# A change to a kernel

A Trainium2 kernel in raw Bass. Each change is traced through the code before it is run; then its result is given, and at the end why.

## The inputs

From the reference program:

~~~python
kernel_name = 'mk_gnn_ffn_d1_gnn_r8_162dd4'
~~~

The reference program's inputs, by name, type and shape:

~~~text
x: float32 [1250, 768]
src: int32 [21250]
dst: int32 [21250]
L0_gnn_W1: float32 [768, 2048]
L0_gnn_att_src1: float32 [4, 512]
L0_gnn_att_dst1: float32 [4, 512]
L0_gnn_b1: float32 [2048]
L0_gnn_W2: float32 [2048, 768]
L0_gnn_att_src2: float32 [1, 768]
L0_gnn_att_dst2: float32 [1, 768]
L0_gnn_b2: float32 [768]
L0_ffn_Wr: float32 [768, 8]
L0_ffn_w1: float32 [8, 768, 384]
L0_ffn_w3: float32 [8, 768, 384]
L0_ffn_w2: float32 [8, 384, 768]
L0_ffn_s1: float32 [768, 384]
L0_ffn_s3: float32 [768, 384]
L0_ffn_s2: float32 [384, 768]
~~~

## The kernel

This version passes the check below. Parts that the changes do not touch are left out, as marked.

~~~python
from contextlib import ExitStack
import numpy as np
import concourse.bass as bass
from concourse import mybir
ALU = mybir.AluOpType
ACT = mybir.ActivationFunctionType
AX = mybir.AxisListType
F32 = mybir.dt.float32
F16 = mybir.dt.float16
BF16 = mybir.dt.bfloat16
I32 = mybir.dt.int32
U32 = mybir.dt.uint32
# ... lines 13 to 18 left out
def build(nc, x, src, dst, W1, as1, ad1, b1, W2, as2, ad2, b2, Wr, w1, w3, w2, s1, s3, s2, out):
    N, D = x.shape
    NE = src.shape[0]
    H, C = as1.shape
# ... lines 23 to 25 left out
    KD = D // 128
# ... lines 27 to 42 left out
    NB = len(DB)
# ... lines 44 to 90 left out
    XTR = at(o, [128, 3, 2, KD, T], F16); o += 9024
    W1S = at(o, [128, KD, 2, C], F16); o += 12288
# ... lines 93 to 106 left out
    W1F = at(o_ct, [128, KD, C], F32)
# ... lines 108 to 125 left out
    X2T = at(o_e, [128, 2, KD, N], F16)
# ... lines 127 to 141 left out
    XGT = [at(o_e + b * 9408, [128, 2, KD, SLOTS], F16) for b in range(2)]
# ... lines 143 to 182 left out
    WRS = small([128, KD, 2, E], F16)
    WRG = small([128, KD, E], F32)
# ... lines 185 to 215 left out
    XTD = dram("xt_d", [NT, 128, 2 * KD * T], F16)
# ... lines 217 to 223 left out
    with ctx:
# ... lines 225 to 298 left out
        s_y2 = sem("y_exp")
        s_y3 = sem("y_elu")
        s_y5 = sem("h1_hi")
        s_y6 = sem("h1_lo")
        s_h1s = [sem(f"h1_stored{b}") for b in range(2)]
        s_a2 = sem("al2_part_done")
        s_a2r = sem("al2_rows_kept_then_scaled")
        s_a2c = sem("al2_columns_done")
        s_vs = sem("v2_split")
        s_w2g = [sem(f"w2_in_slot{b}") for b in range(3)]
        s_w2h = sem("w2_hi")
        s_w2l = sem("w2_lo")
        s_ht = [sem(f"h1_loaded{b}") for b in range(4)]
        s_pj2 = sem("projection2_done")
        s_h2h = sem("h2_hi")
        s_h2l = sem("h2_lo")
        s_xr = [sem(f"x_residual_loaded{j}") for j in range(NT)]
        s_xb = sem("x_plus_bias")
        s_at2 = sem("attention2_done")
        s_x2 = sem("x2_made")
        s_xn2 = sem("x2_normalised")
        s_xns = [sem(f"xn2_stored{b}") for b in range(2)]
        s_x2t = sem("x2_transposed")
        s_x2h = sem("x2T_hi")
        s_x2lo = sem("x2T_lo")
        s_wrl = sem("router_loaded")
        s_lg = sem("logits_done")
        s_lgm = sem("logits_shifted")
        s_pe = sem("probs_exp")
        s_wg = [sem(f"ffn_weights_loaded{q}") for q in range(3)]
        s_wgh = sem("ffn_weights_hi")
        s_wgl = sem("ffn_weights_lo")
        s_gdn = sem("gate_done")
        s_udn = sem("up_done")
        s_sg = sem("silu_made")
        s_gx = sem("gate_times_up")
        s_ah = sem("act_hi")
        s_alo = sem("act_lo")
        s_s3 = sem("scores_split")
        s_s3t = sem("scores_transposed")
        s_s3c = sem("scores_rows_made")
        s_sd3 = sem("shared_down_done")
        s_sdc = sem("shared_copied")
        s_sdr = sem("shared_added")
        s_rr = sem("rank_rows_done")
        s_rk = sem("rank_rows_used")
        s_ind = sem("slots_onehot_made")
        s_tk = sem("token_table_done")
        s_tok = sem("token_table_made")
        s_xg = [sem(f"rows_gathered{b}") for b in range(XGN)]
        s_xgt = sem("rows_transposed")
        s_xgh = sem("rows_hi")
        s_xgl = sem("rows_lo")
        s_ed = sem("expert_down_done")
        s_yo = sem("expert_rows_made")
        s_tkf = sem("slot_numbers_made")
        s_wsl = sem("slot_weights_made")
        s_ysc = [sem(f"expert_rows_added_to_out{b}") for b in range(4)]
        s_fin = sem("x2_and_shared_stored")
        block = ctx.enter_context(nc.Block())
        def w1_use(h, k):
            return KD * (h - 1) + k
        def w1_in(h, k):
            if h == 0:
                return W1F[:, k, :], s_wst[0], 16
            u = w1_use(h, k)
            return WST[:, u % 2, 0:C], s_wst[u % 2], 16 * (u // 2 + 1 + (1 - u % 2))
        def step(h, b, i):
            return NT * (NB * h + b) + i
        def ht_use(j):
            return (HT[0], s_ht[0], 16) if j == 0 else (HT[1 + (j - 1) % 3], s_ht[1 + (j - 1) % 3], 16 * (1 + (j - 1) // 3))
        def x_tile(h, q):
            return (Q0 + q) % NT if h == 0 else q
        def x_use(h, q):
            return Q0 + NT * h + q
        def max_row(h):
            return ROWM[:, :] if 0 < h < H else ROW[:, 0, :]
        def bank2(j):
            return (0, 2, 6)[j % 3]
        def mask_use(h, j):
# ... lines 379 to 395 stand in the diff
                return range(g - NG + W2_EARLY, g - NG + W2_EARLY + 1)
            if h == H:
                return range(W2_EARLY, NCH)
            return range(0)
        HALF = 2304
        ROWS = (slice(0, 112), slice(112, T))
        def ffn_weights(n):
            if n == 0:
                return s1, s3, s2
            return w1[n - 1], w3[n - 1], w2[n - 1]
        @block.sync
        def _(sp):
            sp.dma_start(ED[:, 0], src.rearrange("(a q p) -> q a p", a=2, p=T)).then_inc(s_edges, 16)
            sp.dma_start(ED[:, 1], dst.rearrange("(a q p) -> q a p", a=2, p=T)).then_inc(s_edges, 16)
            for n, (a, b) in enumerate(PIECES):
                for r in ROWS:
                    sp.dma_start(XA[r, a:b, :], x[T * a:T * b, :].rearrange("(i p) d -> p i d", p=T)[r]
                                 ).then_inc(s_x[n], 16)
            sp.dma_start(W1F[:, :, :], W1[:, 0:C].rearrange("(k p) c -> p k c", p=128)).then_inc(s_wst[0], 16)
            with nc.allow_non_contiguous_dma(reason="one small column load"):
                sp.dma_start(b1c[:, :], b1.rearrange("(c p) -> p c", p=128)).then_inc(s_bias, 16)
            def load_w(u, view):
                sp.wait_ge(s_wl, KD + max(u - 1, 0))
                sp.dma_start(WST[:, u % 2, :], view).then_inc(s_wst[u % 2], 16)
            def load_al(h):
                if h:
                    sp.wait_ge(s_hl, NT * h)
                for r in ROWS:
                    n = r.stop - r.start
                    sp.dma_start(AR1[r, 0, :], as1[h:h + 1, :].to_broadcast([n, C])).then_inc(s_arep, 16)
                    sp.dma_start(AR1[r, 1, :], ad1[h:h + 1, :].to_broadcast([n, C])).then_inc(s_arep, 16)
            def load_w1_rows(h, ks):
                for k in ks:
                    load_w(w1_use(h, k), W1[128 * k:128 * k + 128, C * h:C * h + C])
            def store_xt(i):
                sp.wait_ge(s_xtl, i + 1)
                sp.dma_start(XTD[i], XTR[:, i % 3].rearrange("p a k n -> p (a k n)")).then_inc(s_xts[i % 3], 16)
            def slot_uses(v):
                return 16 * (v // 3 + 1)
            def load_xt(h, q):
                v = x_use(h, q)
                i = x_tile(h, q)
                if v - 3 < NT:
                    sp.wait_ge(s_xts[v % 3], slot_uses(v - 3))
                sp.wait_ge(s_proj, v - 3 - Q0 + 1)
                if h == 0:
                    sp.wait_ge(s_xts[i % 3], slot_uses(i))
                sp.dma_start(XTR[:, v % 3].rearrange("p a k n -> p (a k n)"), XTD[i]).then_inc(s_xts[v % 3], 16)
            def load_v2(ch):
                if ch >= 3:
                    sp.wait_ge(s_vp, 2 * (ch - 2))
                sp.dma_start(WV[ch % 3][:, :], W2[128 * ch:128 * ch + 128, :]).then_inc(s_w2g[ch % 3], 16)
            load_al(0)
            for i in range(NT):
                store_xt(i)
            sp.wait_ge(s_xT, NT)
            sp.dma_start(A2R[:, 0, :], as2.to_broadcast([128, D])).then_inc(s_a2v, 16)
            sp.dma_start(A2R[:, 1, :], ad2.to_broadcast([128, D])).then_inc(s_a2v, 16)
            for ch in range(3):
                load_v2(ch)
            for q in range(3, NT):
                load_xt(0, q)
            load_w1_rows(1, range(2))
            for ch in range(3, 8):
                load_v2(ch)
            load_al(1)
            def chain_row(h):
                sp.wait_ge(s_alc, h + 1)
                sp.dma_start(ALD[h], TR[0:NT, :]).then_inc(s_ald, 16)
                sp.wait_ge(s_ald, 16 * (h + 1))
                if h:
                    sp.wait_ge(s_mu, NT * h)
                if h == H:
                    sp.wait_ge(s_p1, NT * NB * H)
                    sp.wait_ge(s_p2, NT * NB * H)
                for r in ROWS:
                    sp.dma_start(max_row(h)[r, :], ALD[h:h + 1].rearrange("o a n -> o (a n)"
                                                                          ).to_broadcast([r.stop - r.start, N])
                                 ).then_inc(s_row, 16)
            def load_masks(h, t):
                u = (NT // 2) * (h - 1) + t
                if u < 2:
                    sp.wait_ge(s_mu, NT)
                else:
                    sp.wait_ge(s_mu, NT * (1 + (u - 2) // (NT // 2)) + 2 * ((u - 2) % (NT // 2)) + 2)
                for r in ROWS:
                    sp.dma_start(MSKL[u % 2][r, :, :],
                                 MSKD[2 * t:2 * t + 2].rearrange("j p n -> p j n")[r]).then_inc(s_ml[u % 2], 16)
            def chain_shift(h):
                sp.wait_ge(s_aac, h + 1)
                sp.dma_start(AAD[h], TR[:, :]).then_inc(s_aad, 16)
                sp.wait_ge(s_aad, 16 * (h + 1))
                if h:
                    sp.wait_ge(s_p1, NT * NB * h)
                    sp.wait_ge(s_p2, NT * NB * h)
                for r in ROWS:
                    sp.dma_start(ROW[r, :, :].rearrange("p a n -> p (a n)"),
                                 AAD[h:h + 1].rearrange("o a n -> o (a n)").to_broadcast([r.stop - r.start, 2 * N])
                                 ).then_inc(s_rows, 16)
            def store_h1(k):
                h, b = divmod(k, NB)
                j0, nj = TB[b].start, len(TB[b])
                sp.wait_ge(s_y6, CH * (k + 1))
                for part in range(2):
                    sp.dma_start(H1D[j0:j0 + nj, :, part, CH * h:CH * h + CH, :].rearrange("j p c n -> p j (c n)"),
                                 H1O[k % 2][:, part, 0:nj, :, :].rearrange("p j c n -> p j (c n)")
                                 ).then_inc(s_h1s[k % 2], 16)
            chain_row(0)
            load_w1_rows(1, range(2, KD))
            for i in range(3):
                load_xt(1, i)
            for ch in range(8, NCH):
                load_v2(ch)
            for j in range(NT):
                sp.wait_ge(s_mm, j + 1)
                for r in ROWS:
                    sp.dma_start(MSKD[j, r], MSK[r, j % 2, :]).then_inc(s_ms[j % 2], 16)
            for i in range(3, 6):
                load_xt(1, i)
            chain_shift(0)
            for i in range(6, NT):
                load_xt(1, i)
            for b in range(2):
                sp.wait_ge(s_ms[b], 32 * (NT // 2))
            def load_w2(ch):
                if ch == 0:
                    sp.wait_ge(s_mu, NT * H)
                if ch >= 3:
                    sp.wait_ge(s_w2l, ch - 2)
                u = NCH + ch
                sp.dma_start(W2G[u % 3][:, :], W2[128 * ch:128 * ch + 128, :]).then_inc(s_w2g[u % 3], 16)
            for h in range(H):
                if h + 1 < H:
                    if h:
                        store_h1(NB * h - 1)
                        for i in range(3, NT):
                            load_xt(h + 1, i)
                    else:
                        for t in range(2):
                            load_masks(1, t)
                    chain_row(h + 1)
                    load_masks(h + 1, 2)
                    if h + 2 < H:
                        load_al(h + 2)
                        load_w1_rows(h + 2, range(2))
                    load_masks(h + 1, 3)
                    load_masks(h + 1, 4)
                    if h + 2 < H:
                        load_w1_rows(h + 2, range(2, KD))
                    store_h1(NB * h)
                    chain_shift(h + 1)
                    if h + 2 < H:
                        for t in range(2):
                            load_masks(h + 2, t)
                    else:
                        sp.dma_start(WRG[:, :, :], Wr.rearrange("(k p) e -> p k e", p=128)).then_inc(s_wrl, 16)
                        for ch in range(3):
                            load_w2(ch)
                    if h + 2 < H:
                        for i in range(3):
                            load_xt(h + 2, i)
                    store_h1(NB * h + 1)
                else:
                    store_h1(NB * h - 1)
                    store_h1(NB * h)
                    for ch in range(3, 6):
                        load_w2(ch)
            def load_ht(j):
                place, arrived, value = ht_use(j)
                if j == 0:
                    sp.wait_ge(s_h1s[(NB * H - 3) % 2], 32 * ((NB * H - 3) // 2 + 1))
                    sp.wait_ge(s_h1s[(NB * H - 4) % 2], 32 * ((NB * H - 4) // 2 + 1))
                    sp.wait_ge(s_p6, NT * NB * H)
                elif j == 1:
                    sp.wait_ge(s_a2, NB * H - 1)
                    sp.wait_ge(s_h1s[(NB * H - 2) % 2], 32 * ((NB * H - 2) // 2 + 1))
                elif j == 2:
                    sp.wait_ge(s_a2, NB * H)
                    sp.wait_ge(s_h1s[(NB * H - 1) % 2], 32 * ((NB * H - 1) // 2 + 1))
                elif j >= 4:
                    sp.wait_ge(s_pj2, j - 2)
                sp.dma_start(place[:, :, :, :].rearrange("p a c n -> p (a c n)"),
                             H1D[j].rearrange("p a c n -> p (a c n)")).then_inc(arrived, 16)
            load_ht(0)
            for ch in range(6, 8):
                load_w2(ch)
            store_h1(NB * H - 2)
            for ch in range(8, 11):
                load_w2(ch)
            load_ht(1)
            load_w2(11)
            store_h1(NB * H - 1)
            for ch in range(12, NCH):
                load_w2(ch)
            load_ht(2)
            sp.wait_ge(s_w2l, NCH)
            for t in range(2):
                load_masks(H, t)
            chain_row(H)
            load_ht(3)
            for t in range(2, 5):
                load_masks(H, t)
            load_ht(4)
            chain_shift(H)
            for j in range(5, NT):
                load_ht(j)
            sp.wait_ge(s_pj2, NT)
            for r in ROWS:
                sp.dma_start(B2R[r, :], b2.rearrange("(o d) -> o d", o=1).to_broadcast([r.stop - r.start, D])
                             ).then_inc(s_bias, 16)
            for j in range(NT):
                for r in ROWS:
                    sp.dma_start(X2[r, j, :], x[T * j:T * j + T, :][r]).then_inc(s_xr[j], 16)
            sp.wait_ge(s_p4, NT * NB * (H + 1))
            def weight_part(n, q):
                w = ffn_weights(n)[q]
                place = WG0 if n == 0 and q < 2 else WG
                sp.dma_start(place[:, HALF * q:HALF * q + HALF].rearrange("p (k i) -> p k i", i=w.shape[1]),
                             w.rearrange("(k p) i -> p k i", p=128)).then_inc(s_wg[q], 16)
            weight_part(0, 0)
            weight_part(0, 1)
            def store_xn(i):
                sp.wait_ge(s_xn2, i + 1)
                for r in ROWS:
                    sp.dma_start(XND[T * i:T * i + T, :][r], XN2[r, i % 2, :]).then_inc(s_xns[i % 2], 16)
            for i in range(NT - 1):
                store_xn(i)
            sp.wait_ge(s_at2, NT)
            weight_part(0, 2)
            store_xn(NT - 1)
            def load_ffn(n):
                for q in range(3):
                    sp.wait_ge(s_wgh, 3 * (n - 1) + q + 1)
                    sp.wait_ge(s_wgl, 3 * (n - 1) + q + 1)
# ... lines 630 to 641 left out
        def _(pool):
# ... lines 643 to 681 left out
            for k in range(KD):
                w = w1_in(1, k)[0]
                pool.wait_ge(s_wh, KD + k + 1)
# ... lines 685 to 758 left out
        def _(act):
# ... lines 760 to 783 left out
            for i in range(NT):
# ... lines 785 to 792 left out
                if 4 <= i < 4 + KD:
# ... lines 794 to 800 left out
            w1_hi(1, range(KD))
# ... lines 802 to 883 left out
            for h in range(H):
# ... lines 885 to 893 left out
                for g in range(NG):
                    b, c = g // (CH + 1), g % (CH + 1) - 1
                    cur = CUR_STEPS[h][g]
# ... lines 897 to 899 left out
                    if h + 1 < H:
                        p_steps(h + 1, NEXT_STEPS[h][g] // 2)
# ... lines 902 to 904 left out
                    if h + 1 < H:
                        p_steps(h + 1, NEXT_STEPS[h][g] - NEXT_STEPS[h][g] // 2)
                    if h + 2 < H and g in W1_AT:
                        w1_hi(h + 2, (W1_AT[g],))
# ... lines 909 to 1011 left out
        def _(dve):
# ... lines 1013 to 1053 left out
            def w1_lo(h, ks):
                for k in ks:
                    dve.wait_ge(s_wh, KD * h + k + 1)
# ... lines 1057 to 1072 left out
            def xt_lo(i):
# ... lines 1074 to 1078 left out
                if 4 <= i < 4 + KD:
# ... lines 1080 to 1167 left out
            def p_leaky(h, b, i):
                q = step(h, b, i)
                lo, n = DB[b]
                dve.wait_ge(s_p1, q + 1)
                V.scalar_tensor_tensor(TMP[:, q % NTMP, 0:n], ROW[:, 0, lo:lo + n], AL[:, 0, h, i:i + 1],
                                       TMP[:, q % NTMP, 0:n], ALU.add, ALU.max).then_inc(s_p2, 1)
            def p_count(h, b, i):
                q = step(h, b, i)
                lo, n = DB[b]
                dve.wait_ge(s_p3, q + 1)
                V.scalar_tensor_tensor(TMP[:, q % NTMP, 0:n], TMP[:, q % NTMP, 0:n], 1.0, CT[:, i, lo:lo + n], ALU.min,
                                       ALU.mult).then_inc(s_p4, 1)
            def p_lo(h, b, i):
                q = step(h, b, i)
                lo, n = DB[b]
                dve.wait_ge(s_p5, q + 1)
                V.tensor_tensor(P[:, i, 1, lo:lo + n], TMP[:, q % NTMP, 0:n], P[:, i, 0, lo:lo + n], ALU.subtract
                                ).then_inc(s_p6, 1)
            p_made = [0] * (H + 1)
            def p_steps(h, n):
                for u in range(p_made[h], min(p_made[h] + n, NT * NB + 2)):
                    if u < NT * NB:
                        p_leaky(h, *divmod(u, NT))
                    if 1 <= u <= NT * NB:
                        p_count(h, *divmod(u - 1, NT))
                    if 2 <= u:
                        p_lo(h, *divmod(u - 2, NT))
                p_made[h] = min(p_made[h] + n, NT * NB + 2)
            for j in range(NT):
                chain_max(0, j)
                if j % 3 == 2:
                    h_lo(1, j // 3)
            chain_shift(0)
            chain_shift_rows(0)
            def den_read(h, b):
                a = NG * h + (CH + 1) * b
                n = DB[b][1]
                dve.wait_ge(s_att, a + 1)
                V.reciprocal(RDEN[:, 0:n], PS[:, a % 4, 0:n]).then_inc(s_rd, 1)
            def att_read(h, b, c):
                a = NG * h + (CH + 1) * b + c + 1
                y = CH * (NB * h + b) + c
                n = DB[b][1]
                if c == 0:
                    dve.wait_ge(s_rd, NB * h + b + 1)
                dve.wait_ge(s_att, a + 1)
                if y >= 3:
                    dve.wait_ge(s_y6, y - 2)
                V.tensor_tensor(YB[:, y % 3, 0:n], PS[:, a % 4, 0:n], RDEN[:, 0:n], ALU.mult).then_inc(s_y1, 1)
            def y_elu(h, b, c):
                y = CH * (NB * h + b) + c
                n = DB[b][1]
                dve.wait_ge(s_y2, y + 1)
                V.scalar_tensor_tensor(YB[:, y % 3, 0:n], YB[:, y % 3, 0:n], -1.0, RB[:, 0:n], ALU.add,
                                       ALU.min).then_inc(s_y3, 1)
            def h1_lo(h, b, c):
                k = NB * h + b
                y = CH * k + c
                n, nj = DB[b][1], len(TB[b])
                dve.wait_ge(s_y5, y + 1)
                V.scalar_tensor_tensor(H1O[k % 2][:, 1, 0:nj, c, :], YB[:, y % 3, 0:n].rearrange("p (j n) -> p j n", n=T),
                                       SX, H1O[k % 2][:, 0, 0:nj, c, :], ALU.mult, ALU.subtract).then_inc(s_y6, 1)
            def w2_lo(ch):
                dve.wait_ge(s_w2h, ch + 1)
                V.scalar_tensor_tensor(W2S[ch][:, 1, :], W2G[(NCH + ch) % 3][:, :], SW, W2S[ch][:, 0, :], ALU.mult,
                                       ALU.subtract).then_inc(s_w2l, 1)
            for h in range(H):
                if h + 1 < H:
                    for i in range(NT // 3 if h == 0 else 0, NT):
                        h_lo(h + 1, i)
                        p_steps(h, PJ_STEPS[h][i])
                else:
                    p_steps(h, 2)
                maxed = 0
                for g in range(NG):
                    b, c = g // (CH + 1), g % (CH + 1) - 1
                    cur = CUR_STEPS[h][g]
                    if c < 0:
                        den_read(h, b)
                    else:
# ... lines 1248 to 1254 stand in the diff
                    p_steps(h, cur // 2)
                    if h + 1 < H:
# ... lines 1257 to 1266 stand in the diff
                    if h + 1 < H:
                        p_steps(h + 1, NEXT_STEPS[h][g] - NEXT_STEPS[h][g] // 2)
                    if c >= 0:
                        h1_lo(h, b, c)
                    if h + 2 < H and g in W1_AT:
                        w1_lo(h + 2, (W1_AT[g],))
                    for ch in w2_at(h, g):
                        w2_lo(ch)
            for ch in w2_at(H, 0):
                w2_lo(ch)
            dve.wait_ge(s_a2, NB * H)
            V.tensor_copy(A2W[:, :], PS[0:12, 4, 0:500]).then_inc(s_a2r, 1)
            dve.wait_ge(s_a2c, 1)
            AC = PS[0:T, 5, 0:2 * NT].rearrange("p (j a) -> p a j", a=2)
            V.tensor_scalar(AL[:, :, H, :], AC, 1.0 / (SX * SW), None, ALU.mult).then_inc(s_a2r, 1)
            chain_row(H)
            def h2_lo(j):
                dve.wait_ge(s_h2h, j + 1)
                b = bank2(j)
                V.memset(H2[j][:, 0, D:D + 1], 1.0).then_inc(s_h2l, 1)
                V.memset(H2[j][:, 1, D:D + 1], 0.0).then_inc(s_h2l, 1)
                V.scalar_tensor_tensor(H2[j][:, 1, 0:D].rearrange("p (a n) -> p a n", a=2),
                                       PS[0:T, b:b + 2, 0:DH], 1.0 / SW,
                                       H2[j][:, 0, 0:D].rearrange("p (a n) -> p a n", a=2), ALU.mult,
                                       ALU.subtract).then_inc(s_h2l, 1)
            dve.wait_ge(s_wh, KD * H + 1)
            V.scalar_tensor_tensor(WRS[:, :, 1, :], WRG[:, :, :], SW, WRS[:, :, 0, :], ALU.mult, ALU.subtract
                                   ).then_inc(s_wl, 1)
            h2_lo(0)
            for j in range(NT):
                chain_max(H, j)
            chain_shift(H)
            h2_lo(1)
            chain_shift_rows(H)
            for j in range(2, NT):
                p_steps(H, P2_STEPS[j])
                h2_lo(j)
            def x2t_lo(i):
                dve.wait_ge(s_x2h, i + 1)
                b = 2 * (i % 2)
                V.tensor_tensor(X2T[:, 1, :, T * i:T * i + T].rearrange("p (a k) n -> p a k n", a=2),
                                PS[:, b:b + 2, 0:375].rearrange("p a (k n) -> p a k n", n=T),
                                X2T[:, 0, :, T * i:T * i + T].rearrange("p (a k) n -> p a k n", a=2),
                                ALU.subtract).then_inc(s_x2lo, 1)
            for j in range(NT):
                dve.wait_ge(s_at2, j + 1)
                b = 4 + 2 * (j % 2)
                link(V.reciprocal(ZZ[:, j:j + 1], PS[0:T, b + 1, DH - 1:DH]))
                link(V.tensor_scalar(ZZ[:, j:j + 1], ZZ[:, j:j + 1], 1.0 / SX, None, ALU.mult))
                dve.wait_ge(s_xb, j + 1)
                link(V.scalar_tensor_tensor(X2[:, j, 0:DH + 1], PS[0:T, b, 0:DH + 1], ZZ[:, j:j + 1],
                                            X2[:, j, 0:DH + 1], ALU.mult, ALU.add))
                V.scalar_tensor_tensor(X2[:, j, DH + 1:D], PS[0:T, b + 1, 0:DH - 1], ZZ[:, j:j + 1],
                                       X2[:, j, DH + 1:D], ALU.mult, ALU.add).then_inc(s_x2, 1)
                dve.wait_ge(s_x2, j + 1)
                norm(X2, BS, MV, (j,), len(PIECES) + 1 + j)
                if j >= 2:
                    dve.wait_ge(s_x2t, j - 1)
                    dve.wait_ge(s_xns[j % 2], 32 * (j // 2))
                V.tensor_scalar(XN2[:, j % 2, :], X2[:, j, :], MV[:, j, 0:1], SD[:, j:j + 1], ALU.subtract,
                                ALU.mult).then_inc(s_xn2, 1)
                if j:
                    x2t_lo(j - 1)
            def ffn_lo(n, q):
                dve.wait_ge(s_wgh, 3 * n + q + 1)
                V.scalar_tensor_tensor(WS[n % 2][:, 1, HALF * q:HALF * q + HALF],
                                       (WG0 if n == 0 and q < 2 else WG)[:, HALF * q:HALF * q + HALF], SW,
                                       WS[n % 2][:, 0, HALF * q:HALF * q + HALF], ALU.mult, ALU.subtract
                                       ).then_inc(s_wgl, 1)
            ffn_lo(0, 0)
            x2t_lo(NT - 1)
            ffn_lo(0, 1)
            ffn_lo(0, 2)
            dve.wait_ge(s_lg, 1)
            dve.wait_ge(s_const, 23 + KD)
            link(V.tensor_scalar(LG[:, :, :], PS[0:T, 5, 0:NT * E].rearrange("p (j e) -> p j e", e=E),
                                 1.0 / (SX * SW), None, ALU.mult))
            link(V.tensor_reduce(RK[:, 0, :], LG[:, :, :], AX.X, ALU.max))
            V.tensor_tensor(LG[:, :, :], LG[:, :, :], RK[:, 0, :].unsqueeze(2).to_broadcast([T, NT, E]),
                            ALU.subtract).then_inc(s_lgm, 1)
# ... lines 1347 to 1467 left out
        def _(pe):
# ... lines 1469 to 1480 left out
            def x_T(i):
# ... lines 1482 to 1485 left out
                for k in range(KD):
# ... lines 1487 to 1510 left out
            def proj(h, tiles=range(NT)):
                pe.wait_ge(s_wl, KD * (h + 1))
                for i in tiles:
# ... lines 1514 to 1520 left out
                    for k in range(KD):
                        ins = mm3(PS[0:T, 6 + i % 2, :], lambda a: XTR[:, v % 3, a, k, :],
                                  lambda b: W1S[:, k, b, :], k == 0, k == KD - 1)
# ... lines 1524 to 1537 left out
            counts(range(T0, ET))
            pe.wait_ge(s_cs, 1)
            M(PS[:, 7, 0:1], onesf[:, :], MX[:, 0:1], start=True, stop=True).then_inc(s_once, 1)
            pe.wait_ge(s_cs, 2)
            total = pe.value_load(flag[0:1, 0:1])
            with pe.If(total != TOTAL):
                with pe.Fori(0, NC) as c:
                    pe.wait_ge(s_gk, 2 * c)
                    M(PS[0:T, 5, 0:KC], OL[:, ET, :], iok[:, 0, :], start=True, stop=False)
                    with pe.Fori(0, ET // 2) as t:
                        for u in range(2):
                            pe.wait_ge(s_go, c * ET + 2 * t + u + 1)
                            M(PS[0:T, 5, 0:KC], OL[:, bass.ds(2 * t + u, 1), :], OR[:, u, 0, :], start=False,
                              stop=False).then_inc(s_gu, 1)
                    M(PS[0:T, 5, 0:KC], OL[:, ET, :], iok[:, 0, :], start=False, stop=True).then_inc(s_gd, 1)
            pe.wait_ge(s_ctok, 2)
            for j in range(NT):
                if j >= 3:
                    pe.wait_ge(s_mm, j - 2)
                b = 2 * (j % 3)
                for i in range(NT):
                    ins = nc.tensor.transpose(PH[0:T, col16(b, i):col16(b, i) + T], CT[:, i, T * j:T * j + T], idh[0:T, 0:T])
                ins.then_inc(s_mt, 1)
                if j % 3 == 2:
                    proj(1, (j // 3,))
            pe.wait_ge(s_hl, NT + 3)
            chain_shift(0)
            proj(1, range(NT // 3, NT))
            def att(h, b, c):
                a_ = NG * h + (CH + 1) * b + c + 1
                t = a_ % 4
                lo, n = DB[b]
                if a_ >= 4:
                    k0, c0 = divmod(a_ - 4, CH + 1)
                    if c0 == 0:
                        pe.wait_ge(s_rd, k0 + 1)
                    else:
                        pe.wait_ge(s_y1, CH * k0 + c0)
                else:
                    pe.wait_ge(s_mm, NT)
                for i in range(NT):
                    if c < 0:
                        pe.wait_ge(s_p6, step(h, b, i) + 1)
                        for part in range(2):
                            ins = M(PS[:, t, 0:n], ones[:, :], P[:, i, part, lo:lo + n],
                                    start=i == 0 and part == 0, stop=i == NT - 1 and part == 1)
                    else:
                        hb = HB[h % 2]
                        for pa, pb in ((0, 0), (0, 1), (1, 0)):
                            ins = M(PS[:, t, 0:n], hb[:, i, pa, 128 * c:128 * c + 128],
                                    P[:, i, pb, lo:lo + n], start=i == 0 and pa + pb == 0,
                                    stop=i == NT - 1 and pa == 1)
                        if c == CH - 1 and i < NT - 1:
                            ins.then_inc(s_pf, 1)
                ins.then_inc(s_att, 1)
            def al2(k):
                h, b = divmod(k, NB)
                n, nj = DB[b][1], len(TB[b])
                pe.wait_ge(s_y6, CH * (k + 1))
                if k == 0:
                    pe.wait_ge(s_vs, 1)
                for c in range(CH):
                    for part in range(2):
                        ins = M(PS[0:12, 4, 0:n], V2S[:, CH * h + c, 8 - 4 * b:20 - 4 * b],
                                H1O[k % 2][:, part, 0:nj, c, :], start=k + c + part == 0,
                                stop=k == NB * H - 1 and c == CH - 1 and part == 1)
                ins.then_inc(s_a2, 1)
            def al2_columns():
                pe.wait_ge(s_a2r, 1)
                for b in range(NB):
                    for j in TB[b]:
                        lo = T * (j - TB[b].start)
                        ins = M(PS[0:T, 5, 2 * j:2 * j + 2], A2W[:, lo:lo + T], SEL[:, b, :], start=True, stop=True)
                ins.then_inc(s_a2c, 1)
            for h in range(H):
                if h and h + 1 < H:
                    proj(h + 1)
                for g in range(NG):
                    b, c = g // (CH + 1), g % (CH + 1) - 1
                    if c == CH - 1 and NB * h + b:
# ... lines 1618 to 1624 stand in the diff
                ht, arrived, value = ht_use(j)
                pe.wait_ge(arrived, value)
                if j < 2:
                    pe.wait_ge(s_y1, CH * NB * H - 2 + 2 * j)
                if j >= 3:
                    pe.wait_ge(s_h2l, 3 * (j - 2))
                b = bank2(j)
                for ch in range(NCH):
                    if j == 0:
                        pe.wait_ge(s_w2l, ch + 1)
                        if ch == 4:
                            al2(NB * H - 1)
                    if j == 1:
                        if ch == 2:
                            al2_columns()
                        if ch == 6:
                            chain_row(H)
                    for q in range(2):
                        ins = mm3(PS[0:T, b + q, 0:DH], lambda a: ht[:, a, ch, :],
                                  lambda r: W2S[ch][:, r, DH * q:DH * q + DH], ch == 0, ch == NCH - 1)
                ins.then_inc(s_pj2, 1)
                if j == 2:
                    chain_shift(H)
            def x2_T(i):
                pe.wait_ge(s_xn2, i + 1)
                if i >= 2:
                    pe.wait_ge(s_x2lo, i - 1)
                b = 2 * (i % 2)
                for k in range(KD):
                    ins = nc.tensor.transpose(PS[:, b + k // 3, T * (k % 3):T * (k % 3) + T],
                                              XN2[:, i % 2, 128 * k:128 * k + 128], idf[0:T, 0:T])
                ins.then_inc(s_x2t, 1)
            pe.wait_ge(s_aac, H + 1)
            pe.wait_ge(s_h2l, 3 * (NT - 1))
            for j in range(NT):
                if j >= 2:
                    pe.wait_ge(s_x2, j - 1)
                b = 4 + 2 * (j % 2)
                for i in range(NT):
                    if j == 0:
                        pe.wait_ge(s_h2l, 3 * (i + 1))
                    for b_ in range(NB):
                        if j == TB[b_].start:
                            pe.wait_ge(s_p6, step(H, b_, i) + 1)
                    for q, (lo, n) in enumerate(((0, DH + 1), (DH + 1, DH))):
                        ins = mm3(PS[0:T, b + q, 0:n], lambda a: P[:, i, a, T * j:T * j + T],
                                  lambda r: H2[i][:, r, lo:lo + n], i == 0, i == NT - 1)
                ins.then_inc(s_at2, 1)
                if j:
                    x2_T(j - 1)
            def logits(j):
                for k in range(KD):
                    ins = mm3(PS[0:T, 5, E * j:E * j + E], lambda a: X2T[:, a, k, T * j:T * j + T],
                              lambda r: WRS[:, k, r, :], k == 0, k == KD - 1)
                return ins
            pe.wait_ge(s_wl, KD * H + 1)
            pe.wait_ge(s_x2, NT - 1)
            pe.wait_ge(s_x2lo, NT - 2)
            for j in range(NT - 2):
                logits(j)
            x2_T(NT - 1)
            pe.wait_ge(s_x2lo, NT)
            for j in range(NT - 2, NT):
                ins = logits(j)
            ins.then_inc(s_lg, 1)
            def gate_or_up(n, q, wb, rhs, w, m):
                if n:
                    pe.wait_ge((s_sg, s_gx)[q], n)
                for k in range(KD):
                    ins = mm3(PS[:, 6 + q, 0:w],
                              lambda a: wb[:, a, HALF * q + INNER * k + 128 * m:HALF * q + INNER * k + 128 * m + 128],
                              lambda r: rhs(r, k), k == 0, k == KD - 1)
                ins.then_inc((s_gdn, s_udn)[q], 1)
            def rank_rows(r):
                j, k = divmod(r, 2)
                t = 3 * (r % 2)
                if r >= 2:
                    pe.wait_ge(s_rk, r - 1)
                else:
                    pe.wait_ge(s_s3c, 3)
# ... lines 1705 to 1757 left out
            def rows_T(g):
# ... lines 1759 to 1765 left out
                for k in range(KD):
# ... lines 1767 to 1815 left out
~~~

## The check

Each version is built for the chip and then run in the instruction-level simulator with its race detector on. The run must end, and the outputs must be finite and agree with the reference within bounds. A version can fail by a data race, a semaphore race, a deadlock, NaN or inf, wrong values, a read of memory that it has not written, or a refusal by the build. The simulator fills memory that was never written with NaN and refuses most reads of bytes that still belong to an earlier tile. The race detector takes semaphore waits and drains, with what follows from them, as order. Queue order serves between TensorE's matmuls and transposes, except in the row-tile case below; on another engine it does not order a compute instruction's write after an earlier compute instruction's read, whatever the distance. It also counts as data races, when nothing orders them, two engines on one PSUM bank and 32-partition quadrant, reads included; two matmuls from different row tiles of one tiling mode into one bank and quadrant; and two Pool instructions in which different Q7 cores both read or both write the same 16 partitions, the cores being counted from each operand's start partition. A wait on an engine's compute instruction covers its earlier compute instructions. Most reads of SBUF or PSUM bytes last written under another tensor's name are refused, padding included.

## Change 1, to the kernel above

~~~diff
--- before.py
+++ after.py
@@ -379,17 +379,19 @@
             u = (NT // 2) * (h - 1) + j // 2
             return u % 2, 32 * (u // 2 + 1)
         PJ_STEPS = [[0, 0, 0, 0, 2, 2, 2, 2, 2, 2], [1] * NT, [1] * NT]
-        CUR_STEPS = [[3, 3, 2, 2, 2, 2, 2, 2, 2, 0, 0, 0, 0, 0, 0],
-                     [2, 2, 2, 2, 2, 2, 2, 0, 0, 0, 0, 0, 0, 0, 0],
-                     [2, 2, 2, 2, 2, 2, 2, 0, 0, 0, 0, 0, 0, 0, 0],
+        CUR_STEPS = [[3, 3, 3, 3, 3, 2, 2, 1, 0, 0, 0, 0, 0, 0, 0],
+                     [3, 3, 3, 3, 3, 2, 2, 1, 0, 0, 0, 0, 0, 0, 0],
+                     [3, 3, 2, 2, 2, 2, 2, 2, 2, 0, 0, 0, 0, 0, 0],
                      [3, 3, 3, 3, 2, 2, 2, 0, 0, 0, 0, 0, 0, 0, 0]]
-        MAX_STEPS = [0, 0, 2, 2, 2, 2, 2, 0, 0, 0, 0, 0, 0, 0, 0]
-        NEXT_STEPS = [[0, 0, 0, 0, 0, 0, 0, 0, 0, 0, 0, 2, 2, 2, 2],
-                      [0, 0, 0, 0, 0, 0, 0, 0, 0, 0, 0, 2, 2, 2, 2],
+        MAX_STEPS = [[0, 0, 0, 0, 0, 2, 2, 2, 2, 2, 0, 0, 0, 0, 0],
+                     [0, 0, 0, 0, 0, 2, 2, 2, 2, 2, 0, 0, 0, 0, 0],
+                     [0, 0, 2, 2, 2, 2, 2, 0, 0, 0, 0, 0, 0, 0, 0]]
+        NEXT_STEPS = [[0, 0, 0, 0, 0, 0, 0, 0, 0, 0, 0, 0, 0, 0, 2],
+                      [0, 0, 0, 0, 0, 0, 0, 0, 0, 0, 0, 0, 0, 0, 2],
                       [0, 0, 0, 0, 0, 0, 0, 0, 0, 0, 0, 3, 3, 3, 3]]
         W2_EARLY = 8
-        W1_AT = {3: 0, 4: 1, 5: 2, 6: 3, 7: 4, 8: 5}
-        ROW_AT, SHIFT_AT = 1, 10
+        W1_AT = {6: 0, 7: 1, 10: 2, 11: 3, 12: 4, 13: 5}
+        ROW_AT, SHIFT_AT = 1, [12, 12, 10]
         P2_STEPS = [0, 0, 0, 0, 6, 6, 6, 6, 6, 2]
         def w2_at(h, g):
             if h == H - 1 and g >= NG - W2_EARLY:
@@ -1248,7 +1250,7 @@
                         att_read(h, b, c)
                     if h + 1 < H and g == ROW_AT:
                         chain_row(h + 1)
-                    if h + 1 < H and g == SHIFT_AT:
+                    if h + 1 < H and g == SHIFT_AT[h]:
                         chain_shift_rows(h + 1)
                     if h == 0 and g == CH:
                         v2_split()
@@ -1257,10 +1259,10 @@
                         p_steps(h + 1, NEXT_STEPS[h][g] // 2)
                     if c >= 0:
                         y_elu(h, b, c)
-                    if h + 1 < H and MAX_STEPS[g]:
-                        for j in range(maxed, maxed + MAX_STEPS[g]):
+                    if h + 1 < H and MAX_STEPS[h][g]:
+                        for j in range(maxed, maxed + MAX_STEPS[h][g]):
                             chain_max(h + 1, j)
-                        maxed += MAX_STEPS[g]
+                        maxed += MAX_STEPS[h][g]
                         if maxed == NT:
                             chain_shift(h + 1)
                     p_steps(h, cur - cur // 2)
@@ -1618,7 +1620,7 @@
                         al2(NB * h + b - 1)
                     if h + 1 < H and g == ROW_AT:
                         chain_row(h + 1)
-                    if h + 1 < H and g == SHIFT_AT:
+                    if h + 1 < H and g == SHIFT_AT[h]:
                         chain_shift(h + 1)
                     att(h, b, c)
             for j in range(NT):
~~~

### Trace

1. The diff, hunk by hunk.
 - `CUR_STEPS`: rows 0 to 2 are redistributed. This changes when ACT and DVE make P pieces (TMP, P, s_p1..s_p6).
 - `MAX_STEPS`: becomes per head. It sets when `chain_max` runs on DVE (masks MSKL, s_mu).
 - `NEXT_STEPS`: rows 0 and 1 shrink from 8 to 2.
 - `W1_AT`: the W1 split (WST slots, W1S, s_wh, s_wl) moves from g = 3..8 to g = 6, 7, 10, 11, 12, 13.
 - `SHIFT_AT`: becomes the list [12, 12, 10], indexed in DVE and PE.
 - DVE: `SHIFT_AT[h]` guards `chain_shift_rows`, and `MAX_STEPS[h][g]` drives `chain_max`.
 - PE: `SHIFT_AT[h]` guards `chain_shift`.
 The sync queue is unchanged.

2. Constants. The rows have 15 entries, so NG = 15. With `g // (CH + 1)` and the three-way `V2S[..., 8 - 4 * b:20 - 4 * b]`, NB = 3 and CH = 4. `PJ_STEPS` rows have NT = 10 entries. Four `CUR_STEPS` rows and three `NEXT_STEPS` rows give H = 4. The W1_AT values 0..5 give KD = 6. A head has NT*NB + 2 = 32 P steps.

3. Are all 32 steps still made per head?
 - h = 0: PJ from i = 3 gives 12, CUR gives 15+2+2+1 = 20, total 32.
 - h = 1: NEXT 2 + PJ 10 + CUR 20 = 32.
 - h = 2: 2 + 10 + (3+3+14) = 32.
 - h = 3: 12 + 2 + 18 = 32.
 The totals close.

4. Are the steps made early enough? `att(h, b, -1)` waits `s_p6` up to step(h, b, 9)+1, so the DVE count must be 10(b+1)+2 before `den_read(h, b)`.
 - Block 0 needs 12 before g = 0: heads 0, 1 and 2 have exactly 12, head 3 has 14.
 - Block 1 needs 22 before g = 5: heads 0 and 1 have 12+15 = 27, head 2 has 24, head 3 has 14+14 = 28.
 - Block 2 needs 32 before g = 10: all have 32, by g = 8 at the latest.
 No stall arises here.

5. Are the masks delivered in time for `chain_max`? `load_masks(1, 3)` has u = 3 and waits s_mu ≥ 10+2+2 = 14, met by j = 0..3. `load_masks(1, 4)` has u = 4 and waits s_mu ≥ 16, met by j = 0..5. With the new row 0, DVE runs j = 0,1 at g = 5, 2,3 at g = 6 and 4,5 at g = 7. Pair 6,7 at g = 8 needs mask 3 and pair 8,9 at g = 9 needs mask 4. Before those masks the sync queue issues `load_al(2)`, which waits s_hl ≥ 20 (head 1's projection, finished in the PJ loop), and `load_w1_rows(2, range(2))`, which waits s_wl ≥ 11 and 12, both from earlier heads. Masks close. The sync queue leaves mask 4 only after DVE reaches the end of `chain_max` at g = 7.

6. Next in the sync queue for h = 0 is `load_w1_rows(h + 2, range(2, KD))`. `load_w` waits `s_wl >= KD + max(u - 1, 0)` with u = w1_use(2, k) = 6 + k, so k waits for 11 + k:
 - k = 2 waits 13: `w1_lo(2, 0)`, now at g = 6.
 - k = 3 waits 14: `w1_lo(2, 1)`, g = 7.
 - k = 4 waits 15: `w1_lo(2, 2)`, g = 10.
 - k = 5 waits 16: `w1_lo(2, 3)`, now at g = 11 (formerly g = 6).
 Loads against uses: k = 2 is used at g = 10 and its load is released at g = 6; k = 4 is used at g = 12 and released at g = 10; k = 5 is used at g = 13 and released at g = 11. Taken alone, the WST ring moves.

7. What stands behind those loads in the sync queue? The order is `load_w1_rows(h + 2, range(2, KD))`, then `store_h1(NB * h)`, then `chain_shift(h + 1)`. So `store_h1(0)` is not issued until s_wl reaches 16, that is, until DVE has run the W1 split at the end of its g = 11. The store's own wait, `s_y6 >= 4`, is met at g = 4 and is not the limit.

8. Does anything before the end of g = 11 need `store_h1(0)` complete? H1O has two slots: `H1O[k % 2]`. Block k = 0 and block k = 2 share slot 0. Block 2 of head 0 begins its columns at g = 11 (b = 2, c = 0). In DVE at g = 11 the order is `att_read`, `y_elu`, `h1_lo(h, b, c)`, then `w1_lo(h + 2, (W1_AT[g],))`. `h1_lo(0, 2, 0)` has y = 8 and does `dve.wait_ge(s_y5, 9)`, "h1_hi". That increment comes from the instruction that writes `H1O[0][:, 0, ...]` for block 2, which overwrites bytes that the part-0 DMA of `store_h1(0)` reads.

9. The high-half writer is in left-out lines, so its wait is not printed. What can order it after the store? The completion signal of the store is `s_h1s[0]`, and no printed DVE or PE line of the head loop waits on it. `h1_lo` itself, which overwrites part 1 of the same slot, waits only on s_y5. In the passing version, which must be free of a race between the store's DMA read and both overwrites, the protection therefore likely comes ahead of s_y5, as a wait on s_h1s[0] ≥ 32 by the high-half writer. The Trainium skill's DMA page says the completion semaphore is the ordering available to a kernel.

10. Cycle for h = 0:
 - sync: `load_w` for k = 5 waits s_wl ≥ 16; `store_h1(0)` is behind it.
 - DVE: the 16th s_wl increment is `w1_lo(2, 3)` at g = 11, behind `h1_lo(0, 2, 0)`, which waits s_y5 ≥ 9.
 - high-half writer: column y = 8 waits for `store_h1(0)`.
 Does it matter whether ACT issues `w1_hi` before or after its h1 column? No: DVE's printed order alone puts `h1_lo` ahead of `w1_lo`.

11. Would the old table close this? k = 3 stood at g = 6, so s_wl = 16 came before g = 11 and the sync queue issued `store_h1(0)` in time. With the new one, g = 11 is the first column of block 2, exactly one place too late. Could Pool supply the 16th s_wl? Pool's printed W1 work is `w1_in(1, k)` only, head 1, already counted in the 12.

12. Remaining places. `SHIFT_AT[0] = 12`: DVE `chain_shift_rows(1)` and PE `chain_shift(1)` agree on g, and `chain_max` ends at g = 9, which runs `chain_shift`. SP's `chain_shift(1)` also lies behind the blocked load, so it would come after g = 11. `NEXT_STEPS` starts at g = 14, after the shift. Whether ACT's left-out lines compare against SHIFT_AT cannot be seen. Head 1 has the same W1_AT pattern (blocks 3 and 5 share slot 1).

13. Weighing. Step counts, masks and shift positions hold. The delayed W1 split places `store_h1(NB * h)` behind a load released only at the end of g = 11, while the first column of block 2 needs that store. The circle depends on fixed queue orders and not on timing, so it occurs on every schedule, in head 0. Among the unprinted links is the s_h1s wait, which the H1O reuse makes likely. The forecast is a hang.

Verdict before the run: it deadlocks (chance of passing: 5 in 100).

### Result

The version deadlocked.

~~~text
DeadlockException: Deadlock detected!
simulate(): machine quiescent with 7 timeline(s) still parked — deadlock:
  Core 0: SP waits for DVE, DVE waits for ACT, ACT waits for SP.
  The program has branches, so an instruction said to be still to come may never run.
  Core 0: SP is stuck at I-403 (DMACopy, kernel.py:421): weight_slot_used (Sem122) is 15 and must be >= 16. DVE I-4468 (TensorScalarPtr, kernel.py:1059) would add 1, but comes 1 instruction after I-4466, where DVE is stuck; 9 more instructions would add to it.
  Core 0: DVE is stuck at I-4466 (TensorScalarPtr, kernel.py:1230): h1_hi (Sem171) is 8 and must be >= 9. ACT I-1859 (Activation, kernel.py:869) would add 1, but comes 1 instruction after I-1858, where ACT is stuck; 39 more instructions would add to it.
  Core 0: ACT is stuck at I-1858 (EventSemaphore, just before kernel.py:869): h1_stored0 (Sem173) is 0 and must be >= 32. SP I-405 (DMACopy, kernel.py:502) would add 16, but comes 1 instruction after I-403, where SP is stuck; 11 more instructions would add to it.
  Core 0: PL is stuck at I-967 (EventSemaphore, just before kernel.py:693): biases_loaded (Sem105) is 16 and must be >= 48. SP I-646 (DMACopy, kernel.py:606) would add 16, but comes 145 instructions after I-403, where SP is stuck; 1 more instruction would add to it.
  Core 0: PE is stuck at I-8147 (EventSemaphore, just before kernel.py:1474): weight_slot_used (Sem122) is 15 and must be >= 18. DVE I-4468 (TensorScalarPtr, kernel.py:1059) would add 1, but comes 1 instruction after I-4466, where DVE is stuck; 9 more instructions would add to it.
~~~

## Trying a fix

Step 10 found it. `weight_slot_used` at 15 of 16 holds SP's last WST load; `h1_hi` at 8 of 9 holds DVE before its sixteenth split; `h1_stored0` at 0 of 32 holds ACT. `store_h1(NB * h)` must precede those loads, in head 1 too.

~~~diff
--- before.py
+++ after.py
@@ -543,7 +543,7 @@
                     load_masks(h + 1, 3)
                     load_masks(h + 1, 4)
+                    store_h1(NB * h)
                     if h + 2 < H:
                         load_w1_rows(h + 2, range(2, KD))
-                    store_h1(NB * h)
                     chain_shift(h + 1)
                     if h + 2 < H:
~~~

The store needs only `s_y6` from g = 4 and follows masks released by g = 7, so slot reuse at g = 11 has its store in heads 0 and 1. The last W1 load leaves after g = 11, before its use at g = 13 and the row shift at g = 12. Store order and counts stay. The risk is a second fault in left-out ACT or chain lines, which the deadlock hid; it looks small. Chance of passing: 88 in 100.

The patched version passed the check.

The run confirms that the reordered queue completes, heads 0 and 1 included; it was not run on a chip. The patch cures the fault, with every wait and the new tables kept. The load called "SP's last WST load" is the last of head 0's pass; head 1's pass issues more. The "sixteenth split" is the one that brings `s_wl` to 16, `w1_lo(2, 3)`, and need not be DVE's own sixteenth. The cause's "must precede those loads" is too strong: only the k = 5 load has to follow the store, since k = 4 is released at g = 10. `chain_shift(h + 1)` still stands behind the k = 5 load.

## Why change 1 failed

An in-order queue holds every later item behind a wait, so a store that frees a slot must not stand behind a load whose release comes after that slot's reuse. The rule comes from the code's queues and the message. Before the change, chunk k = 3 was split at g = 6, ahead of block 2. A chip would hang too: the Trainium skill's page on debugging hangs lists unsatisfiable semaphore waits as a cause.

The trace in hindsight. The forecast of a hang was right, and for the right cause. Steps 6 to 10 decided it, and they hold.

Step 9 inferred the wait on `s_h1s[0]` from the reuse of H1O because the writer's lines are left out; the message settles it as an ACT wait. Step 10 left open how ACT orders `w1_hi`, and that was not needed.

Step 12's same pattern in head 1 also counts out: there k = 5 waits for 22, supplied by k = 3 at g = 11. The failing version never reached it; the patched version moves the store in both heads and ran to the end.

To carry over. When an in-order queue's loads wait on a consumer whose schedule moves later, list what stands behind them on that queue. Check that no engine needs one of those items, such as a store that frees a two-slot buffer, before the moved consumer can run.
